# A change to a kernel

A Trainium2 kernel in raw Bass. Each change is traced through the code before it is run; then its result is given, and at the end why.

## The inputs

From the reference program:

~~~python
kernel_name = 'mk_gnn_resnorm_d1_gnn_r64_036fb8'
_drawn_inputs = setup_inputs
def setup_inputs(seed: int=0):
    np.random.seed(seed)
    _w = jnp.asarray
    def _rec_inputs():
        import jax
        import jax.numpy as jnp
        _gk = jax.random.key(seed)
        x = -0.0002117 + 1 * jax.random.normal(jax.random.fold_in(_gk, 1), (50000, 512), jnp.float32)
        _s = jax.random.randint(jax.random.fold_in(_gk, 2), (6250,), 0, 50000, jnp.int32)
        _d = jax.random.randint(jax.random.fold_in(_gk, 3), (6250,), 0, 50000, jnp.int32)
        _loop = jnp.arange(50000, dtype=jnp.int32)
        src = jnp.concatenate([_s, _d, _loop])
        dst = jnp.concatenate([_d, _s, _loop])
        _o = jnp.argsort(dst, stable=True)
        src = src[_o]
        dst = dst[_o]
        return (x, src, dst)
    x, src, dst = _rec_inputs()
    def _L0_gnn_setup():
        import jax, jax.numpy as jnp
        import numpy as np
        N_NODES = 50000
        N_EDGES = 1500000
        D = 512
        LN_EPS = 1e-05
        def _layer_norm(x, gamma, beta):
            mu = jnp.mean(x, axis=-1, keepdims=True)
            var = jnp.mean(jnp.square(x - mu), axis=-1, keepdims=True)
            return (x - mu) * jax.lax.rsqrt(var + LN_EPS) * gamma + beta
        key = jax.random.key(seed)
        ks = jax.random.split(key, 8)
        scale = 1.0 / np.sqrt(D)
        return {'node_feature': jax.random.normal(ks[0], (N_NODES, D), dtype=jnp.float32), 'edge_index': jax.random.randint(ks[1], (2, N_EDGES), 0, N_NODES, dtype=jnp.int32), 'W_l': jax.random.uniform(ks[2], (D, D), jnp.float32, -scale, scale), 'b_l': jnp.zeros((D,), jnp.float32), 'W_r': jax.random.uniform(ks[3], (D, D), jnp.float32, -scale, scale), 'gamma': jnp.ones((D,), jnp.float32), 'beta': jnp.zeros((D,), jnp.float32)}
    _L0_gnn_all = _L0_gnn_setup()
    _L0_gnn_in = {k: v for k, v in _L0_gnn_all.items() if k in ('W_l', 'b_l', 'W_r', 'gamma', 'beta')}
    del _L0_gnn_all
    return {'x': x, 'src': src, 'dst': dst, 'L0_gnn_W_l': _L0_gnn_in['W_l'], 'L0_gnn_b_l': _L0_gnn_in['b_l'], 'L0_gnn_W_r': _L0_gnn_in['W_r'], 'L0_gnn_gamma': _L0_gnn_in['gamma'], 'L0_gnn_beta': _L0_gnn_in['beta']}
def setup_inputs(seed=0):
    import zlib
    import numpy as np
    out = dict(_drawn_inputs(seed))
    spreads = {'L0_gnn_b_l': (0.0, 0.1), 'L0_gnn_gamma': (1.0, 0.2), 'L0_gnn_beta': (0.0, 0.28)}
    factors = {}
    for name, (base, spread) in spreads.items():
        noise = np.random.default_rng([zlib.crc32(name.encode()), seed]).standard_normal(out[name].shape)
        drawn = base * np.exp(spread * noise) if base else spread * noise
        out[name] = jnp.asarray(drawn.astype(out[name].dtype))
    for name, factor in factors.items():
        out[name] = (out[name] * factor).astype(out[name].dtype)
    return out
~~~

## The kernel

This version passes the check below. Parts that the changes do not touch are left out, as marked.

~~~python
import concourse.bass as bass
from concourse import mybir
from contextlib import ExitStack
LANES = 128
PAIR = 2
UNROLL = 6
WINDOW = 128
STRIDE = 120
RUN = WINDOW - STRIDE + 1
FAR = 1 << 20
class Step:
    def __init__(self, at, total, reg=None):
# ... lines 13 to 15 left out
    def exists(self):
        return self.reg is not None or 0 <= self.at < self.total
    def times(self, m, k):
        if self.reg is None:
            return m * self.at + k
        return self.reg * (m * UNROLL) + (m * self.at + k)
    def slot(self, n):
        return self.at % n
# ... lines 24 to 37 left out
def gnn_kernel(nc, x, src, dst, w_l, b_l, w_r, gamma, beta, out):
    f32, f32r, i32 = mybir.dt.float32, mybir.dt.float32r, mybir.dt.int32
    ALU, ACT, AX = mybir.AluOpType, mybir.ActivationFunctionType, mybir.AxisListType
    N, D = x.shape
    E = src.shape[0]
    KC = D // LANES
    EPS = 1e-5
    GROUP = PAIR * LANES
    NG = -(-N // GROUP)
    P = max(p for p in range(1, LANES + 1) if E % p == 0)
    C = E // P
# ... lines 49 to 61 left out
    sums = nc.dram_tensor("pass_b_sums", (N, STATW), f32, kind="Internal").ap()
    table = nc.dram_tensor("sum_table", (SROWS, SUMW), f32, kind="Internal").ap()
    ctx = ExitStack()
    with ctx:
        def sb(name, shape, dt=f32):
            return ctx.enter_context(nc.sbuf_tensor(name, shape, dt))
        def sem(name):
            return ctx.enter_context(nc.semaphore(name))
        wl_hi, wl_lo = sb("wl_hi", [LANES, KC, D], f32r), sb("wl_lo", [LANES, KC, D], f32r)
        wr_hi, wr_lo = sb("wr_hi", [LANES, KC, D], f32r), sb("wr_lo", [LANES, KC, D], f32r)
        ws_hi, ws_lo = sb("ws_hi", [LANES, KC, D], f32r), sb("ws_lo", [LANES, KC, D], f32r)
        bias_l, bias_r, bias_s = sb("bias_l", [LANES, D]), sb("bias_r", [LANES, D]), sb("bias_s", [LANES, D])
        ident, ones = sb("ident", [LANES, LANES]), sb("ones", [LANES, LANES])
        eps1, eps4 = sb("eps1", [LANES, 1]), sb("eps4", [LANES, 1])
        X = sb("x_rows", [LANES, UNROLL, PAIR, D])
        G = sb("src_rows", [LANES, 2, PAIR, D])
        ZX = sb("z_rows", [LANES, 2, PAIR, D])
        ZG = sb("z_src", [LANES, 2, PAIR, D])
        XT = sb("z_T", [LANES, 2, PAIR, D])
        T = sb("sums", [LANES, UNROLL, PAIR, STATW])
        XH, XL = sb("z_T_hi", [LANES, 2, PAIR, D], f32r), sb("z_T_lo", [LANES, 2, PAIR, D], f32r)
        SH, SL = sb("mean_T_hi", [LANES, D], f32r), sb("mean_T_lo", [LANES, D], f32r)
        Y = sb("y_rows", [LANES, 2, PAIR, D])
        O = sb("out_rows", [LANES, 2, PAIR, D])
        SEL = sb("same_dst", [LANES, 2, PAIR, LANES])
# ... lines 87 to 91 left out
        xs, gs, ys = stats("xst", UNROLL), stats("gst"), stats("yst")
# ... lines 93 to 99 left out
        def copy_of_list(i):
            return T[0:P, 2 + i // PAIR, i % PAIR, 0:C]
        e_d, e_s, e_next = (copy_of_list(i).bitcast(i32) for i in range(3))
        e_prev, e_run, e_no = (sb(name, [P, C], i32) for name in ("e_prev", "e_run", "e_no"))
        f_a, f_b, f_v, f_nl = (copy_of_list(i) for i in range(4, 8))
        v_sum = sb("v_sum", [P, 1])
# ... lines 106 to 109 left out
        gcol, bcol = sb("gamma_col", [LANES, KC]), sb("beta_col", [LANES, KC])
        blrow = sb("bl_row", [1, D])
        S2 = sb("sum_rows", [LANES, SUMW])
        bwide = T[:, 1, 0, 0:D].rearrange("p (k c) -> p k c", c=LANES)
        PT = [ctx.enter_context(nc.psum_tensor(f"pT{t}", [LANES, D], f32)) for t in range(PAIR)]
        PS = [ctx.enter_context(nc.psum_tensor(f"pS{t}", [LANES, D], f32)) for t in range(PAIR)]
# ... lines 116 to 124 stand in the diff
        b_ld = [sem(f"b_x_in{i}") for i in range(UNROLL)]
        b_st = [sem(f"b_out_stored{i}") for i in range(2)]
        b_ts = [sem(f"b_sums_stored{i}") for i in range(2)]
        b_bn, b_var, b_sd, b_rs, b_nm = (sem("b_x_" + n) for n in ("bn", "var", "sd", "rs", "nm"))
        b_zn, b_T, b_xt, b_hi, b_lo, b_z = (sem("b_" + n) for n in ("z_rows", "z_T_psum", "z_T", "hi", "lo", "product"))
        b_t, b_y, b_ybn, b_yvar, b_ysd, b_yrs, b_ynm, b_out = (
            sem("b_" + n) for n in ("biased", "y", "y_bn", "y_var", "y_sd", "y_rs", "y_nm", "out"))
        b_stage = sem("b_records_staged")
        b_sc = [sem(f"b_scattered{i}") for i in range(UNROLL)]
        a_idx = [sem(f"a_idx_in{i}") for i in range(UNROLL)]
        a_gx = [sem(f"a_x_gathered{i}") for i in range(UNROLL)]
        a_gg = [sem(f"a_src_gathered{i}") for i in range(UNROLL)]
        a_gt = [sem(f"a_sums_gathered{i}") for i in range(UNROLL)]
        a_st = [sem(f"a_out_scattered{i}") for i in range(2)]
        a_bn, a_var, a_sd, a_rs, a_nm = (sem("a_in_" + n) for n in ("bn", "var", "sd", "rs", "nm"))
        a_prep, a_D, a_sel, a_cnt, a_cnt1, a_rc = (
            sem("a_" + n) for n in ("dst_ready", "dst_psum", "same_dst", "count_psum", "count", "rcount"))
        a_zx, a_zg, a_U, a_hi, a_lo, a_z = (
            sem("a_" + n) for n in ("z_rows", "z_src", "diff_sum_T", "hi", "lo", "product"))
        a_t1, a_y, a_ybn, a_yvar, a_ysd, a_yrs, a_ynm, a_out = (
            sem("a_" + n) for n in ("total", "y", "y_bn", "y_var", "y_sd", "y_rs", "y_nm", "out"))
# ... lines 146 to 151 stand in the diff
        def node_rows(dram, s):
            if s.reg is None:
                base = min(s.at * GROUP, N - GROUP)
                rows = dram[base:base + GROUP, :]
            else:
                rows = dram[bass.ds(s.times(GROUP, 0), GROUP), :]
            return rows.rearrange("(p t) d -> p t d", t=PAIR)
        def windows(s):
            def one(t):
                if s.reg is None:
                    b = s.at * PAIR * STRIDE + t * STRIDE
                    return dense[b:b + WINDOW, :]
                return dense[bass.ds(s.times(PAIR * STRIDE, t * STRIDE), WINDOW), :]
            return [one(t) for t in range(PAIR)]
        def b_done(eng):
            for i in range(2):
                eng.wait_ge(b_st[i], 16 * len(range(i, NG, 2)))
                eng.wait_ge(b_ts[i], 16 * len(range(i, NG, 2)))
        def scatters(i):
            return PER_BODY * (i // UNROLL) + sum(QUOTA[:i % UNROLL]) < C
        def wait_alone(eng, semaphore, value):
            eng.wait_ge(semaphore, value)
            eng.sem_inc(s_passed, 1)
        def when_fast(eng, fast, general):
            eng.wait_ge(s_flag, 1)
            bad = eng.value_load(flag[0:1, 0:1], min_val=0, max_val=4 * E)
            with eng.If(bad == 0):
                fast()
            with eng.Else():
# ... lines 181 to 189 left out
        def TILE_DVE(i, n):
            return i * T_DVE + (C * EDGE_DVE + n)
        def TILE_ACT(i, n):
            return i * T_ACT + (C * EDGE_ACT + n)
        def TILE_PE(i, n):
# ... lines 195 to 209 stand in the diff
            for shifted, k in ((e_next, 1), (e_run, RUN + 1)):
                sp.dma_start(shifted[0:P - 1, :],
                             dst[k:k + (P - 1) * C].rearrange("(p c) -> p c", c=C)).then_inc(s_edges, 16)
                sp.dma_start(shifted[P - 1:P, 0:C - k],
# ... lines 214 to 219 stand in the diff
                sp.dma_start(X[:, s.slot(UNROLL), :, :], node_rows(x, s)).then_inc(b_ld[s.slot(UNROLL)], 16)
            def b_store_sums(s):
                sp.wait_ge(b_t, s.times(PAIR, PAIR))
                if s.at == NG - 1:
                    sp.wait_ge(b_ts[s.plus(-1).slot(2)], s.plus(-1).turn(2, 16, 16))
                sp.dma_start(node_rows(sums, s), T[:, s.slot(2), :, :]).then_inc(b_ts[s.slot(2)], 16)
            def b_store(s):
                sp.wait_ge(b_out, s.times(PAIR, PAIR))
                if s.at == NG - 1:
                    sp.wait_ge(b_st[s.plus(-1).slot(2)], s.plus(-1).turn(2, 16, 16))
                sp.dma_start(node_rows(out, s), O[:, s.slot(2), :, :]).then_inc(b_st[s.slot(2)], 16)
            def a_load(n):
                old = n.plus(-UNROLL)
                if old.exists():
                    for done in (a_gx, a_gg, a_gt):
                        wait_alone(sp, done[n.slot(UNROLL)], n.turn(UNROLL, 16 * PAIR))
                    wait_alone(sp, a_prep, old.times(1, 1))
                for t, rows in enumerate(windows(n)):
                    sp.dma_start(IDX[:, n.slot(UNROLL), t, :], rows).then_inc(a_idx[n.slot(UNROLL)], 16)
            def step_b(s):
# ... lines 240 to 245 left out
                if s.at == NG - 2 and s.reg is None:
                    sp.wait_ge(s_tail, 16)
                    for u in range(UNROLL):
                        sp.wait_ge(b_sc[u], 16 * QUOTA[u] * len([i for i in range(u, NG, UNROLL) if scatters(i)]))
# ... lines 250 to 263 left out
            def general():
                sp.wait_ge(s_setup, 1)
# ... lines 266 to 276 left out
                def tile(i, base):
                    sp.dma_start(X[:, 0, 0, :], x[base, :]).then_inc(g_in, 16)
                    sp.dma_start(S2[:, :], table[base, :]).then_inc(g_in, 16)
                    sp.wait_ge(g_act, TILE_ACT(i, 5))
                    sp.dma_start(out[base, :], O[:, 0, 0, :]).then_inc(g_st, 16)
# ... lines 282 to 287 left out
        def _(pool):
            pool.memset(ident[:, :], 0.0).then_inc(s_id0, 1)
# ... lines 290 to 301 left out
            pool.wait_ge(s_viol, 2)
# ... lines 303 to 318 left out
            def step_b(s):
# ... lines 320 to 322 left out
                if n.exists():
                    for t in range(PAIR):
# ... lines 325 to 327 left out
                        pool.tensor_tensor(XL[:, n.slot(2), t, :], XT[:, n.slot(2), t, :],
                                           XH[:, n.slot(2), t, :].bitcast(f32), ALU.subtract).then_inc(b_lo, 1)
            def gather(to, rows, idx, done):
                pool.indirect_dma_start(out=to, out_offset=None, in_=rows,
                                        in_offset=bass.IndirectOffsetOnAxis(ap=idx, axis=0),
                                        bounds_check=N - 1, oob_is_err=False).then_inc(done, 16)
# ... lines 334 to 340 left out
            def gather_sources(n):
# ... lines 342 to 344 left out
                for t in range(PAIR):
                    gather(G[:, n.slot(2), t, :], x[:, :], IDX[:, q, t, 0:1], a_gg[q])
# ... lines 347 to 353 left out
            def step_a(s):
                n, y = s.plus(4), s.plus(-2)
                if n.exists() and (s.reg is not None or n.at >= EARLY):
                    gather_rows(n)
                    gather_sums(n)
                if y.exists():
                    for t in range(PAIR):
                        wait_alone(pool, a_out, y.times(PAIR, t + 1))
                        pool.indirect_dma_start(
                            out=out[:, :], out_offset=bass.IndirectOffsetOnAxis(ap=NID[:, y.slot(UNROLL), t:t + 1], axis=0),
                            in_=O[:, y.slot(2), t, :], in_offset=None,
                            bounds_check=N - 1, oob_is_err=False).then_inc(a_st[y.slot(2)], 16)
# ... lines 366 to 372 stand in the diff
                    gather_sources(Step(n, NA))
                wait_alone(pool, b_y, NG * PAIR)
                for n in range(EARLY):
                    gather_rows(Step(n, NA))
                b_done(pool)
                for n in range(EARLY):
# ... lines 379 to 385 stand in the diff
                    wait_alone(pool, g_dve, CHUNK_DVE(k, EDGE_DVE))
                    pool.indirect_dma_start(
                        out=table[:, :], out_offset=bass.IndirectOffsetOnAxis(ap=NID[0:P, 0, 0:1], axis=0),
                        in_=S2[0:P, :], in_offset=None, bounds_check=SROWS - 1, oob_is_err=True,
                        compute_op=ALU.add).then_inc(g_add, 16)
            when_fast(pool, fast, general)
        @block.vector
        def _(dve):
            v = nc.vector
            links = [0]
            def link(ins):
                links[0] += 1
                ins.then_inc(s_chain, 1)
                dve.wait_ge(s_chain, links[0])
            v.memset(e_next[:, :], N)
            v.memset(e_prev[:, :], -1)
            v.memset(e_run[:, :], N).then_inc(s_pad, 1)
            v.memset(eps1[:, :], EPS)
            v.memset(eps4[:, :], EPS / 4)
            v.memset(REC[:, :, :], FAR)
            dve.wait_ge(s_edges, 16 * 8)
# ... lines 407 to 423 stand in the diff
            link(v.tensor_scalar(f_a[:, :], f_a[:, :], float(FAR), None, ALU.mult))
            link(v.tensor_tensor(REC[:, 0:C, 2], f_a[:, :], e_d[:, :], ALU.add))
            link(v.tensor_scalar(f_nl[:, :], f_nl[:, :], float(-FAR), float(FAR), ALU.mult, ALU.add))
            link(v.tensor_tensor(f_a[:, :], e_no[:, :], e_d[:, :], ALU.subtract))
            link(v.tensor_tensor(REC[:, 0:C, 3], f_a[:, :], f_nl[:, :], ALU.add))
            v.tensor_copy(lane_no[:, :], IDX[:, 0, 0, 0:1]).then_inc(s_viol, 1)
            dve.wait_ge(s_viol, 2)
            for t in range(PAIR):
                link(v.tensor_scalar(slot_far[:, t:t + 1], lane_no[:, :], float(STRIDE), float(FAR),
                                     ALU.is_ge, ALU.mult))
# ... lines 434 to 465 stand in the diff
            def minus_mean(st, s, rs_done, done):
                dve.wait_ge(rs_done, s.times(1, 1))
                v.scalar_tensor_tensor(out=st[4][:, s.slot(st[6]), :], in0=st[1][:, s.slot(2), :, 0], scalar=-1.0,
                                       in1=st[3][:, s.slot(st[6]), :], op0=ALU.mult, op1=ALU.mult).then_inc(done, 1)
            def y_stats(s, t, y_done, bn_done):
                dve.wait_ge(y_done, s.times(PAIR, t + 1))
                v.bn_stats(ys[0][:, s.slot(2), t, :], Y[:, s.slot(2), t, :]).then_inc(bn_done, 1)
            def y_aggr(s, t, bn_done, var_done):
                wait_alone(dve, bn_done, s.times(PAIR, t + 1))
                v.bn_aggr(ys[1][:, s.slot(2), t, :], ys[0][:, s.slot(2), t, :]).then_inc(var_done, 1)
            def step_b(s):
                n, e = s.plus(3), s.plus(-1)
                slot = s.slot(2)
                def total(t):
                    dve.wait_ge(b_z, s.times(PAIR, t + 1))
                    if s.plus(-2).exists() and t == 0:
                        dve.wait_ge(b_ts[slot], s.turn(2, 16))
                    v.tensor_tensor(T[:, slot, t, 0:D], PZ[slot][t][:, :], bias_s[:, :], ALU.add).then_inc(b_t, 1)
                def rectified(t):
# ... lines 485 to 487 left out
                    v.scalar_tensor_tensor(out=Y[:, slot, t, :], in0=T[:, slot, t, 0:D], scalar=0.0,
                                           in1=X[:, s.slot(UNROLL), t, :], op0=ALU.max, op1=ALU.add).then_inc(b_y, 1)
                def x_stats(t):
# ... lines 491 to 494 left out
                    v.bn_stats(xs[0][:, n.slot(2), t, :], X[:, n.slot(UNROLL), t, :]).then_inc(b_bn, 1)
# ... lines 496 to 515 left out
                if n.exists():
                    for t in range(PAIR):
                        wait_alone(dve, b_bn, n.times(PAIR, t + 1))
                        v.bn_aggr(xs[1][:, n.slot(2), t, :], xs[0][:, n.slot(2), t, :]).then_inc(b_var, 1)
# ... lines 520 to 529 left out
            def step_a(s):
                e, m, n, g = s.plus(-1), s.plus(1), s.plus(2), s.plus(3)
                slot, q = s.slot(2), s.slot(UNROLL)
                def total(t):
# ... lines 534 to 539 left out
                    v.scalar_tensor_tensor(out=Y[:, slot, t, :], in0=PZ[slot][t][:, :], scalar=RC[:, slot, t:t + 1],
                                           in1=T[:, q, t, 0:D], op0=ALU.mult, op1=ALU.add).then_inc(a_t1, 1)
                def rectified(t):
                    dve.wait_ge(a_t1, s.times(PAIR, t + 1))
                    v.scalar_tensor_tensor(out=Y[:, slot, t, :], in0=Y[:, slot, t, :], scalar=0.0,
                                           in1=X[:, q, t, :], op0=ALU.max, op1=ALU.add).then_inc(a_y, 1)
                def same_dst(t):
# ... lines 547 to 549 left out
                    v.tensor_scalar(SEL[:, n.slot(2), t, :], PT[t][:, 0:LANES], DCF[:, n.slot(UNROLL), t:t + 1],
                                    None, ALU.is_equal).then_inc(a_sel, 1)
                def dst_wide():
# ... lines 553 to 562 left out
                    v.tensor_tensor(NID[:, r, :], IDX[:, r, :, 2], slot_far[:, :], ALU.add).then_inc(a_prep, 1)
                def low_part(t):
# ... lines 565 to 567 left out
                    v.tensor_tensor(XL[:, m.slot(2), t, :], PS[t][:, :], XH[:, m.slot(2), t, :].bitcast(f32),
                                    ALU.subtract).then_inc(a_lo, 1)
                def source_stats(t):
# ... lines 571 to 574 left out
                    v.bn_stats(gs[0][:, g.slot(2), t, :], G[:, g.slot(2), t, :]).then_inc(a_bn, 1)
                def source_aggr(t):
                    wait_alone(dve, a_bn, g.times(PAIR, t + 1))
                    v.bn_aggr(gs[1][:, g.slot(2), t, :], gs[0][:, g.slot(2), t, :]).then_inc(a_var, 1)
# ... lines 579 to 584 left out
                if m.exists():
                    dve.wait_ge(a_cnt, m.times(1, 1))
                    v.tensor_scalar(CNT[:, m.slot(2), :], CNT[:, m.slot(2), :], 1.0, None, ALU.add).then_inc(a_cnt1, 1)
# ... lines 588 to 610 left out
                if n.exists():
                    dve.wait_ge(a_sel, n.times(PAIR, PAIR))
                    v.reduce_sum(CNT[:, n.slot(2), :], SEL[:, n.slot(2), :, :], AX.X).then_inc(a_cnt, 1)
# ... lines 614 to 622 left out
                if s.exists():
                    y_aggr(s, 0, a_ybn, a_yvar)
                if s.exists():
                    y_aggr(s, 1, a_ybn, a_yvar)
            def fast():
                run_steps(dve, NG, 5, 2, step_b)
                dve.wait_ge(b_out, NG * PAIR)
                run_steps(dve, NA, 5, 2, step_a)
            def general():
                def count(at):
                    seen = [0]
                    def then(ins):
                        seen[0] += 1
# ... lines 636 to 641 stand in the diff
                    then(v.tensor_copy(DCF[0:P, 0, 0:1], IDX[0:P, 0, 0, 1:2]))
                    then(v.tensor_copy(DB[0:P, 0, 0, 0:P], wide(IDX[0:P, 0, 0, 1:2], P)))
                    dve.wait_ge(g_gat, k * 16 + 16)
                    then(v.bn_stats(gs[0][0:P, 0, 0, :], G[0:P, 0, 0, :]))
                    then(v.bn_aggr(gs[1][0:P, 0, 0, :], gs[0][0:P, 0, 0, :]))
                    dve.wait_ge(g_act, CHUNK_ACT(k, 1))
                    then(v.reciprocal(gs[3][0:P, 0, 0:1], gs[2][0:P, 0, 0:1]))
                    then(v.scalar_tensor_tensor(out=gs[4][0:P, 0, 0:1], in0=gs[1][0:P, 0, 0, 0:1], scalar=-1.0,
                                                in1=gs[3][0:P, 0, 0:1], op0=ALU.mult, op1=ALU.mult))
                    dve.wait_ge(g_pe, CHUNK_PE(k, 1))
                    then(v.tensor_scalar(SEL[0:P, 0, 0, 0:P], PT[0][0:P, 0:P], DCF[0:P, 0, 0:1], None,
                                         ALU.is_equal))
                    then(v.reduce_sum(S2[0:P, D:D + 1], SEL[0:P, 0, 0, 0:P], AX.X))
                    then(v.tensor_tensor(SEL[0:P, 0, 1, 0:P], SEL[0:P, 0, 0, 0:P], earlier[0:P, 0:P], ALU.mult))
                    then(v.reduce_sum(CNT[0:P, 0, 0:1], SEL[0:P, 0, 1, 0:P], AX.X))
                    then(v.tensor_scalar(CNT[0:P, 0, 0:1], CNT[0:P, 0, 0:1], 0.0, None, ALU.is_gt))
                    then(v.tensor_scalar(RC[0:P, 0, 0:1], lane_no[0:P, :], float(N), None, ALU.add))
                    then(v.tensor_tensor(RC[0:P, 0, 0:1], RC[0:P, 0, 0:1], DCF[0:P, 0, 0:1], ALU.subtract))
                    then(v.tensor_tensor(RC[0:P, 0, 0:1], RC[0:P, 0, 0:1], CNT[0:P, 0, 0:1], ALU.mult))
                    then(v.tensor_tensor(NID[0:P, 0, 0:1], RC[0:P, 0, 0:1], DCF[0:P, 0, 0:1], ALU.add))
                    dve.wait_ge(g_pe, CHUNK_PE(k, 2))
                    then(v.tensor_copy(S2[0:P, 0:D], PL[0][0:P, :]))
                    then(v.memset(SEL[0:P, 0, 1, 0:P], 0.0))
                    assert seen[0] == EDGE_DVE
                def tile(i):
# ... lines 667 to 676 left out
                    then(v.scalar_tensor_tensor(out=xs[4][:, 0, 0:1], in0=xs[1][:, 0, 0, 0:1], scalar=-1.0,
                                                in1=xs[3][:, 0, 0:1], op0=ALU.mult, op1=ALU.mult))
                    dve.wait_ge(g_act, TILE_ACT(i, 3))
                    v.tensor_tensor(XL[:, 0, 0, :], PT[0][:, :], XH[:, 0, 0, :].bitcast(f32), ALU.subtract)
                    then(v.tensor_tensor(SL[:, :], PS[0][:, :], SH[:, :].bitcast(f32),
                                         ALU.subtract))
                    dve.wait_ge(g_pe, TILE_PE(i, 2))
                    then(v.tensor_tensor(Y[:, 0, 0, :], PL[0][:, :], bias_r[:, :], ALU.add))
                    then(v.scalar_tensor_tensor(out=Y[:, 0, 0, :], in0=bias_l[:, :], scalar=CNT[:, 0, 1:2],
                                                in1=Y[:, 0, 0, :], op0=ALU.mult, op1=ALU.add))
                    then(v.scalar_tensor_tensor(out=Y[:, 0, 0, :], in0=Y[:, 0, 0, :], scalar=0.0,
                                                in1=X[:, 0, 0, :], op0=ALU.max, op1=ALU.add))
                    then(v.bn_stats(ys[0][:, 0, 0, :], Y[:, 0, 0, :]))
                    then(v.bn_aggr(ys[1][:, 0, 0, :], ys[0][:, 0, 0, :]))
                    dve.wait_ge(g_act, TILE_ACT(i, 4))
                    then(v.reciprocal(ys[3][:, 0, 0:1], ys[2][:, 0, 0:1]))
                    then(v.scalar_tensor_tensor(out=ys[4][:, 0, 0:1], in0=ys[1][:, 0, 0, 0:1], scalar=-1.0,
                                                in1=ys[3][:, 0, 0:1], op0=ALU.mult, op1=ALU.mult))
                    assert seen[0] == T_DVE
                with dve.Fori(0, NT - 1) as i:
                    tile(i)
                tile(NT - 1)
            when_fast(dve, fast, general)
# ... lines 700 to 705 stand in the diff
            def normalized(to, rows, st, slot, t):
                return a.activation(to, rows, ACT.Identity, bias=st[4][:, slot, t:t + 1],
                                    scale=st[3][:, slot, t:t + 1])
            def step_b(s):
                m = s.plus(1)
                if m.exists():
                    for t in range(PAIR):
                        act.wait_ge(b_T, m.times(PAIR, t + 1))
                        if s.plus(-1).exists():
                            act.wait_ge(b_z, s.plus(-1).times(PAIR, t + 1))
# ... lines 716 to 729 stand in the diff
                    act.wait_ge(b_nm, n.times(1, 1))
                    if s.exists():
                        act.wait_ge(b_T, s.times(PAIR, PAIR))
                    for t in range(PAIR):
                        normalized(ZX[:, n.slot(2), t, :], X[:, n.slot(UNROLL), t, :], xs, n.slot(UNROLL),
# ... lines 735 to 744 stand in the diff
                        act.wait_ge(a_st[y.slot(2)], y.turn(2, 16 * PAIR))
                    elif y.at == 0:
# ... lines 747 to 752 stand in the diff
                        if e.exists():
                            act.wait_ge(a_z, e.times(PAIR, t + 1))
                        a.activation(XH[:, m.slot(2), t, :], PS[t][:, :], ACT.Identity).then_inc(a_hi, 1)
                if n.exists():
                    q = n.slot(UNROLL)
# ... lines 758 to 762 left out
                    for t in range(PAIR):
                        normalized(ZG[:, n.slot(2), t, :], G[:, n.slot(2), t, :], gs, n.slot(2), t).then_inc(a_zg, 1)
                        a.activation(ZX[:, n.slot(2), t, :], X[:, q, t, :], ACT.Identity, bias=T[:, q, t, D + 1:D + 2],
                                     scale=T[:, q, t, D:D + 1]).then_inc(a_zx, 1)
            def fast():
                run_steps(act, NG, 5, 2, step_b)
# ... lines 769 to 774 stand in the diff
                                 bias=eps1[0:P, 0:1]).then_inc(g_act, 1)
                    act.wait_ge(g_dve, CHUNK_DVE(k, 6))
                    a.activation(ZG[0:P, 0, 0, :], G[0:P, 0, 0, :], ACT.Identity, bias=gs[4][0:P, 0, 0:1],
                                 scale=gs[3][0:P, 0, 0:1]).then_inc(g_act, 1)
                def tile(i):
                    act.wait_ge(g_dve, TILE_DVE(i, 2))
                    a.activation(xs[2][:, 0, 0:1], xs[1][:, 0, 0, 1:2], ACT.Sqrt, bias=eps1[:, 0:1]).then_inc(g_act, 1)
                    act.wait_ge(g_dve, TILE_DVE(i, 8))
                    normalized(ZX[:, 0, 0, :], X[:, 0, 0, :], xs, 0, 0).then_inc(g_act, 1)
                    act.wait_ge(g_pe, TILE_PE(i, 1))
                    a.activation(XH[:, 0, 0, :], PT[0][:, :], ACT.Identity)
                    a.activation(SH[:, :], PS[0][:, :], ACT.Identity).then_inc(g_act, 1)
                    act.wait_ge(g_dve, TILE_DVE(i, 14))
                    a.activation(ys[2][:, 0, 0:1], ys[1][:, 0, 0, 1:2], ACT.Sqrt, bias=eps4[:, 0:1]).then_inc(g_act, 1)
                    act.wait_ge(g_dve, TILE_DVE(i, 16))
                    normalized(O[:, 0, 0, :], Y[:, 0, 0, :], ys, 0, 0).then_inc(g_act, 1)
# ... lines 791 to 795 left out
        def _(pe):
            m_ = nc.tensor
            def chunk(b, k):
                return b[:, k * LANES:(k + 1) * LANES]
            def product(bank, hi, lo, w_hi, w_lo, wait_hi, wait_lo, start=True, stop=True):
                wait_hi()
                for k in range(KC):
                    m_.matmul(bank, chunk(hi, k), w_hi[:, k, :], start=start and k == 0, stop=False)
                    m_.matmul(bank, chunk(hi, k), w_lo[:, k, :], start=False, stop=False)
                wait_lo()
                for k in range(KC):
                    last = m_.matmul(bank, chunk(lo, k), w_hi[:, k, :], start=False, stop=stop and k == KC - 1)
                return last
# ... lines 809 to 829 stand in the diff
                return last
            def step_b(s):
                n = s.plus(1)
                if n.exists():
                    for t in range(PAIR):
# ... lines 835 to 837 left out
                        transposed(PT[t], ZX[:, n.slot(2), t, :]).then_inc(b_T, 1)
                if s.exists():
                    for t in range(PAIR):
                        if s.plus(-2).exists():
                            pe.wait_ge(b_t, s.plus(-2).times(PAIR, t + 1))
                        product(PZ[s.slot(2)][t][:, :], XH[:, s.slot(2), t, :], XL[:, s.slot(2), t, :], ws_hi, ws_lo,
                                lambda: pe.wait_ge(b_hi, s.times(PAIR, t + 1)),
                                lambda: pe.wait_ge(b_lo, s.times(PAIR, t + 1))).then_inc(b_z, 1)
            def step_a(s):
                m, n, g = s.plus(1), s.plus(2), s.plus(3)
                for t in range(PAIR):
                    if m.exists():
# ... lines 850 to 854 left out
                        for k in range(KC):
                            m_.matmul(chunk(PS[t], k), chunk(ZG[:, m.slot(2), t, :], k),
                                      SEL[:, m.slot(2), t, :], start=True, stop=False)
                            last = m_.matmul(chunk(PS[t], k), chunk(ZX[:, m.slot(2), t, :], k),
                                             SEL[:, m.slot(2), t, :], start=False, stop=True)
                        last.then_inc(a_U, 1)
                    if s.exists():
                        if s.plus(-2).exists():
                            pe.wait_ge(a_t1, s.plus(-2).times(PAIR, t + 1))
                        product(PZ[s.slot(2)][t][:, :], XH[:, s.slot(2), t, :], XL[:, s.slot(2), t, :], wl_hi, wl_lo,
                                lambda: pe.wait_ge(a_hi, s.times(PAIR, t + 1)),
                                lambda: pe.wait_ge(a_lo, s.times(PAIR, t + 1))).then_inc(a_z, 1)
                if g.exists():
                    pe.wait_ge(a_prep, g.times(1, 1))
                    for t in range(PAIR):
                        if n.exists():
                            pe.wait_ge(a_sel, n.times(PAIR, t + 1))
                        m_.transpose(PT[t][:, 0:LANES], DB[:, g.slot(2), t, :], ident[:, :]).then_inc(a_D, 1)
            def fast():
                pe.wait_ge(s_setup, 1)
                run_steps(pe, NG, 5, 2, step_b)
                pe.wait_ge(b_hi, NG * PAIR)
                pe.wait_ge(b_t, NG * PAIR)
# ... lines 878 to 883 stand in the diff
                              start=True, stop=True).then_inc(g_pe, 1)
                    pe.wait_ge(g_dve, CHUNK_DVE(k, 7))
                    pe.wait_ge(g_act, CHUNK_ACT(k, 2))
                    m_.matmul(PL[0][0:P, :], SEL[0:P, 0, 0, 0:P], ZG[0:P, 0, 0, :],
                              start=True, stop=True).then_inc(g_pe, 1)
                def tile(i):
                    pe.wait_ge(g_dve, TILE_DVE(i, 8))
                    pe.wait_ge(g_act, TILE_ACT(i, 2))
                    transposed(PT[0], ZX[:, 0, 0, :])
                    transposed(PS[0], ZG[:, 0, 0, :]).then_inc(g_pe, 1)
                    pe.wait_ge(g_dve, TILE_DVE(i, 9))
                    ready = lambda: None
                    product(PL[0][:, :], XH[:, 0, 0, :], XL[:, 0, 0, :], wr_hi, wr_lo, ready, ready, stop=False)
                    product(PL[0][:, :], SH[:, :], SL[:, :], wl_hi, wl_lo, ready, ready,
# ... lines 898 to 919 left out
~~~

## The check

Each version is built for the chip and then run in the instruction-level simulator with its race detector on. The run must end, and the outputs must be finite and agree with the reference within bounds. A version can fail by a data race, a semaphore race, a deadlock, NaN or inf, wrong values, a read of memory that it has not written, or a refusal by the build. The simulator fills memory that was never written with NaN and refuses most reads of bytes that still belong to an earlier tile. The race detector takes semaphore waits and drains, with what follows from them, as order. Queue order serves between TensorE's matmuls and transposes, except in the row-tile case below; on another engine it does not order a compute instruction's write after an earlier compute instruction's read, whatever the distance. It also counts as data races, when nothing orders them, two engines on one PSUM bank and 32-partition quadrant, reads included; two matmuls from different row tiles of one tiling mode into one bank and quadrant; and two Pool instructions in which different Q7 cores both read or both write the same 16 partitions, the cores being counted from each operand's start partition. A wait on an engine's compute instruction covers its earlier compute instructions. Most reads of SBUF or PSUM bytes last written under another tensor's name are refused, padding included.

## Change 1, to the kernel above

~~~diff
--- before.py
+++ after.py
@@ -116,9 +116,12 @@
         PL = [ctx.enter_context(nc.psum_tensor(f"pL{t}", [LANES, D], f32)) for t in range(PAIR)]
         PR = [ctx.enter_context(nc.psum_tensor(f"pR{t}", [LANES, D], f32)) for t in range(PAIR)]
         PZ = [PL, PR]
+        W_BANKS = (PS + PL, PR + PT[::-1])
         s_w, s_edges, s_small = sem("weights_in"), sem("edges_in"), sem("small_in")
         s_pad, s_id0, s_const = sem("edge_pads_set"), sem("ident_zeroed"), sem("constants_set")
-        s_wT, s_wdone, s_bias, s_setup = sem("weights_T"), sem("weights_split"), sem("bias_psum"), sem("setup_done")
+        s_wT, s_half, s_raw, s_whi, s_wlo = (
+            sem(n) for n in ("weights_T", "gamma_halved", "raw_copied", "weights_hi", "weights_lo"))
+        s_bias, s_setup = sem("bias_psum"), sem("setup_done")
         s_chain, s_viol, s_flagp, s_flag = sem("dve_setup_chain"), sem("violations"), sem("flag_psum"), sem("flag_set")
         s_passed = sem("waits_passed")
         s_tail, s_pool0 = sem("tail_written"), sem("pool_setup_chain")
@@ -146,6 +149,8 @@
         g_zero, g_ld, g_gat, g_add = sem("g_zeroed"), sem("g_edges_in"), sem("g_gathered"), sem("g_added")
         g_dve, g_act, g_pe = sem("g_dve"), sem("g_act"), sem("g_pe")
         g_in, g_st = sem("g_rows_in"), sem("g_stored")
+        g_wT, g_raw, g_whi, g_wlo, g_bias, g_setup = (
+            sem("g_" + n) for n in ("weights_T", "raw_copied", "weights_hi", "weights_lo", "bias_psum", "setup_done"))
         block = ctx.enter_context(nc.Block())
         def wide(ap, n):
             return ap.to_broadcast([ap.shape[0], n])
@@ -195,15 +200,6 @@
             return i * T_PE + (C * EDGE_PE + n)
         @block.sync
         def _(sp):
-            sp.dma_start(G[:, :, :, :].rearrange("p a b d -> p (a b) d"),
-                         w_l.rearrange("(k p) i -> p k i", p=LANES)).then_inc(s_w, 16)
-            sp.dma_start(ZG[:, :, :, :].rearrange("p a b d -> p (a b) d"),
-                         w_r.rearrange("(k p) i -> p k i", p=LANES)).then_inc(s_w, 16)
-            sp.dma_start(gcol[:, :], gamma.rearrange("(k p) -> p k", p=LANES),
-                         allow_slow_non_contiguous=True).then_inc(s_small, 16)
-            sp.dma_start(bcol[:, :], beta.rearrange("(k p) -> p k", p=LANES),
-                         allow_slow_non_contiguous=True).then_inc(s_small, 16)
-            sp.dma_start(blrow[0:1, :], b_l.rearrange("(a d) -> a d", a=1)).then_inc(s_small, 16)
             sp.dma_start(e_d[:, :], dst.rearrange("(p c) -> p c", c=C)).then_inc(s_edges, 16)
             sp.dma_start(e_s[:, :], src.rearrange("(p c) -> p c", c=C)).then_inc(s_edges, 16)
             sp.wait_ge(s_pad, 1)
@@ -214,6 +210,15 @@
                              dst[k + (P - 1) * C:E].rearrange("(p c) -> p c", p=1)).then_inc(s_edges, 16)
             sp.dma_start(e_prev[1:P, :], dst[C - 1:E - 1].rearrange("(p c) -> p c", c=C)).then_inc(s_edges, 16)
             sp.dma_start(e_prev[0:1, 1:C], dst[0:C - 1].rearrange("(p c) -> p c", p=1)).then_inc(s_edges, 16)
+            sp.dma_start(G[:, :, :, :].rearrange("p a b d -> p (a b) d"),
+                         w_l.rearrange("(k p) i -> p k i", p=LANES)).then_inc(s_w, 16)
+            sp.dma_start(ZG[:, :, :, :].rearrange("p a b d -> p (a b) d"),
+                         w_r.rearrange("(k p) i -> p k i", p=LANES)).then_inc(s_w, 16)
+            sp.dma_start(gcol[:, :], gamma.rearrange("(k p) -> p k", p=LANES),
+                         allow_slow_non_contiguous=True).then_inc(s_small, 16)
+            sp.dma_start(bcol[:, :], beta.rearrange("(k p) -> p k", p=LANES),
+                         allow_slow_non_contiguous=True).then_inc(s_small, 16)
+            sp.dma_start(blrow[0:1, :], b_l.rearrange("(a d) -> a d", a=1)).then_inc(s_small, 16)
             def b_load(s):
                 if s.plus(-UNROLL).exists():
                     sp.wait_ge(b_y, s.plus(-UNROLL).times(PAIR, PAIR))
@@ -366,7 +371,7 @@
                 if n.exists() and (s.reg is not None or n.at >= EARLY):
                     gather_sources(n)
             def fast():
-                pool.wait_ge(s_setup, 1)
+                pool.wait_ge(s_viol, 2)
                 run_steps(pool, NG, 5, 2, step_b)
                 for n in range(EARLY):
                     wait_alone(pool, a_idx[n], 16 * PAIR)
@@ -379,7 +384,7 @@
                     gather_sums(Step(n, NA))
                 run_steps(pool, NA, 5, 2, step_a)
             def general():
-                pool.wait_ge(s_setup, 1)
+                pool.wait_ge(g_setup, 1)
                 with pool.Fori(0, C) as k:
                     wait_alone(pool, g_ld, k * 32 + 32)
                     gather(G[0:P, 0, 0, :], x[:, :], IDX[0:P, 0, 0, 0:1], g_gat)
@@ -407,17 +412,16 @@
             dve.wait_ge(s_const, 1)
             link(v.tensor_tensor(f_a[:, :], e_next[:, :], e_d[:, :], ALU.subtract))
             v.tensor_scalar(f_nl[:, :], f_a[:, :], 0.0, None, ALU.is_equal)
-            link(v.tensor_scalar(f_b[:, :], f_a[:, :], 1.0, None, ALU.is_equal))
-            link(v.tensor_tensor(f_v[:, :], f_nl[:, :], f_b[:, :], ALU.add))
-            link(v.tensor_scalar(f_v[:, :], f_v[:, :], -1.0, 1.0, ALU.mult, ALU.add))
-            link(v.tensor_tensor(f_a[:, :], e_s[:, :], e_d[:, :], ALU.not_equal))
-            link(v.tensor_tensor(f_a[:, :], f_a[:, :], f_b[:, :], ALU.mult))
-            link(v.tensor_tensor(f_v[:, :], f_v[:, :], f_a[:, :], ALU.add))
-            link(v.tensor_tensor(f_a[:, :], e_run[:, :], e_d[:, :], ALU.is_equal))
-            link(v.tensor_tensor(f_v[:, :], f_v[:, :], f_a[:, :], ALU.add))
+            link(v.tensor_tensor(f_b[:, :], e_s[:, :], e_d[:, :], ALU.is_equal))
+            link(v.scalar_tensor_tensor(out=f_b[:, :], in0=f_a[:, :], scalar=1.0, in1=f_b[:, :],
+                                        op0=ALU.is_equal, op1=ALU.mult))
+            v.tensor_tensor(f_v[:, :], e_run[:, :], e_d[:, :], ALU.is_equal)
+            link(v.tensor_tensor(f_b[:, :], f_b[:, :], f_nl[:, :], ALU.add))
+            link(v.tensor_tensor(f_v[:, :], f_v[:, :], f_b[:, :], ALU.subtract))
+            link(v.reduce_sum(v_sum[:, :], f_v[:, :], AX.X))
+            link(v.tensor_scalar(v_sum[:, :], v_sum[:, :], float(C), None, ALU.add))
             link(v.tensor_scalar(f_a[0:1, 0:1], e_d[0:1, 0:1], 0.0, None, ALU.not_equal))
-            link(v.tensor_tensor(f_v[0:1, 0:1], f_v[0:1, 0:1], f_a[0:1, 0:1], ALU.add))
-            v.reduce_sum(v_sum[:, :], f_v[:, :], AX.X).then_inc(s_viol, 1)
+            v.tensor_tensor(v_sum[0:1, :], v_sum[0:1, :], f_a[0:1, 0:1], ALU.add).then_inc(s_viol, 1)
             v.tensor_copy(REC[:, 0:C, 0], e_s[:, :])
             v.tensor_copy(REC[:, 0:C, 1], e_d[:, :])
             link(v.tensor_tensor(f_a[:, :], e_prev[:, :], e_d[:, :], ALU.is_equal))
@@ -434,32 +438,20 @@
             dve.wait_ge(s_flagp, 1)
             v.tensor_copy(flag[:, :], PT[0][0:1, 0:1]).then_inc(s_flag, 1)
             dve.wait_ge(s_small, 48)
+            v.tensor_scalar(gcol[:, :], gcol[:, :], 0.5, None, ALU.mult)
             for k in range(KC):
-                v.tensor_copy(bwide[:, k, :], wide(bcol[:, k:k + 1], LANES))
-            link(v.tensor_scalar(gcol[:, :], gcol[:, :], 0.5, None, ALU.mult))
-            raw = (Y, O)
-            scaled = (XT, ZX)
-            for w in range(2):
-                for k in range(KC):
-                    bank = (PS, PL, PR, PT)[k][w]
-                    dve.wait_ge(s_wT, w * KC + k + 1)
-                    v.tensor_copy(raw[w][:, k // PAIR, k % PAIR, :], bank[:, :])
-                    v.tensor_scalar(scaled[w][:, k // PAIR, k % PAIR, :], bank[:, :], gcol[:, k:k + 1], None,
-                                    ALU.mult).then_inc(s_wdone, 1)
-            def flat(b):
-                return b[:, :, :, :].rearrange("p a b d -> p (a b) d")
-            dve.wait_ge(s_wdone, 2 * KC)
-            link(v.tensor_tensor(flat(G), flat(scaled[0]), flat(scaled[1]), ALU.add))
-            for full, hi, lo in ((flat(scaled[0]), wl_hi, wl_lo), (flat(scaled[1]), wr_hi, wr_lo),
-                                 (flat(G), ws_hi, ws_lo)):
-                link(v.tensor_copy(hi[:, :, :], full))
-                v.tensor_tensor(lo[:, :, :], full, hi[:, :, :].bitcast(f32), ALU.subtract)
+                v.tensor_copy(bwide[:, k, :], wide(bcol[:, k:k + 1], LANES)).then_inc(s_half, 1)
+            def low_parts(banks, hi, lo, hi_ready, done, n=0):
+                for k, bank in enumerate(banks):
+                    dve.wait_ge(hi_ready, n + k + 1)
+                    v.scalar_tensor_tensor(out=lo[:, k, :], in0=bank[:, :], scalar=gcol[:, k:k + 1],
+                                           in1=hi[:, k, :].bitcast(f32), op0=ALU.mult,
+                                           op1=ALU.subtract).then_inc(done, 1)
+            dve.wait_ge(s_half, KC)
+            low_parts(W_BANKS[0], ws_hi, ws_lo, s_whi, s_wlo)
+            low_parts(W_BANKS[1], wl_hi, wl_lo, s_whi, s_wlo, KC)
             dve.wait_ge(s_bias, 1)
-            v.tensor_scalar(bias_l[:, :], PS[0][:, :], 0.5, None, ALU.mult)
-            link(v.tensor_scalar(bias_r[:, :], PL[0][:, :], 0.5, None, ALU.mult))
-            v.memset(SEL[:, :, :, :], 0.0)
-            link(v.memset(G[:, :, :, :], 0.0))
-            v.tensor_tensor(bias_s[:, :], bias_l[:, :], bias_r[:, :], ALU.add).then_inc(s_setup, 1)
+            v.tensor_scalar(bias_s[:, :], PS[0][:, :], 0.5, None, ALU.mult).then_inc(s_setup, 1)
             def reciprocal(st, s, sd_ready, done):
                 wait_alone(dve, sd_ready, s.times(1, 1))
                 return v.reciprocal(st[3][:, s.slot(st[6]), :], st[2][:, s.slot(2), :]).then_inc(done, 1)
@@ -636,6 +628,10 @@
                         ins.then_inc(g_dve, 1)
                         wait_alone(dve, g_dve, at(seen[0]))
                     return then, seen
+                low_parts(W_BANKS[0], wr_hi, wr_lo, g_whi, g_wlo)
+                dve.wait_ge(g_bias, 1)
+                v.tensor_scalar(bias_l[:, :], PS[0][:, :], 0.5, None, ALU.mult)
+                v.tensor_scalar(bias_r[:, :], PL[0][:, :], 0.5, None, ALU.mult).then_inc(g_setup, 1)
                 with dve.Fori(0, C) as k:
                     then, seen = count(lambda n: CHUNK_DVE(k, n))
                     dve.wait_ge(g_ld, k * 32 + 32)
@@ -700,6 +696,18 @@
         @block.scalar
         def _(act):
             a = nc.scalar
+            def raw_copies(banks, to, ready, n, done):
+                for k, bank in enumerate(banks):
+                    act.wait_ge(ready, n + k + 1)
+                    a.activation(to[:, k // PAIR, k % PAIR, :], bank[:, :], ACT.Identity).then_inc(done, 1)
+            def high_parts(banks, hi, ready, n, done):
+                for k, bank in enumerate(banks):
+                    act.wait_ge(ready, n + k + 1)
+                    a.activation(hi[:, k, :], bank[:, :], ACT.Identity, scale=gcol[:, k:k + 1]).then_inc(done, 1)
+            raw_copies(W_BANKS[0], Y, s_wT, 0, s_raw)
+            act.wait_ge(s_half, KC)
+            high_parts(W_BANKS[0], ws_hi, s_wT, 0, s_whi)
+            high_parts(W_BANKS[1], wl_hi, s_wT, KC, s_whi)
             def sqrt(sd, mv, slot, eps, ready, value, done):
                 act.wait_ge(ready, value)
                 a.activation(sd[:, slot, :], mv[:, slot, :, 1], ACT.Sqrt, bias=eps[:, 0:1]).then_inc(done, 1)
@@ -716,14 +724,14 @@
                         a.activation(XT[:, m.slot(2), t, :], PT[t][:, :], ACT.Identity).then_inc(b_xt, 1)
                         a.activation(XH[:, m.slot(2), t, :], PT[t][:, :], ACT.Identity).then_inc(b_hi, 1)
                 n, e, y = s.plus(2), s.plus(-1), s.plus(-2)
-                if n.exists():
-                    sqrt(xs[2], xs[1], n.slot(2), eps1, b_var, n.times(PAIR, PAIR), b_sd)
                 if y.exists():
                     act.wait_ge(b_ynm, y.times(1, 1))
                     if y.plus(-2).exists():
                         act.wait_ge(b_st[y.slot(2)], y.turn(2, 16))
                     for t in range(PAIR):
                         normalized(O[:, y.slot(2), t, :], Y[:, y.slot(2), t, :], ys, y.slot(2), t).then_inc(b_out, 1)
+                if n.exists():
+                    sqrt(xs[2], xs[1], n.slot(2), eps1, b_var, n.times(PAIR, PAIR), b_sd)
                 if e.exists():
                     sqrt(ys[2], ys[1], e.slot(2), eps4, b_yvar, e.times(PAIR, PAIR), b_ysd)
                 if n.exists():
@@ -735,10 +743,6 @@
                                    t).then_inc(b_zn, 1)
             def step_a(s):
                 y, e, m, n = s.plus(-2), s.plus(-1), s.plus(1), s.plus(2)
-                if e.exists():
-                    sqrt(ys[2], ys[1], e.slot(2), eps4, a_yvar, e.times(PAIR, PAIR), a_ysd)
-                if n.exists():
-                    sqrt(gs[2], gs[1], n.slot(2), eps1, a_var, n.times(PAIR, PAIR), a_sd)
                 if y.exists():
                     act.wait_ge(a_ynm, y.times(1, 1))
                     if y.plus(-2).exists():
@@ -747,6 +751,10 @@
                         b_done(act)
                     for t in range(PAIR):
                         normalized(O[:, y.slot(2), t, :], Y[:, y.slot(2), t, :], ys, y.slot(2), t).then_inc(a_out, 1)
+                if e.exists():
+                    sqrt(ys[2], ys[1], e.slot(2), eps4, a_yvar, e.times(PAIR, PAIR), a_ysd)
+                if n.exists():
+                    sqrt(gs[2], gs[1], n.slot(2), eps1, a_var, n.times(PAIR, PAIR), a_sd)
                 if m.exists():
                     for t in range(PAIR):
                         act.wait_ge(a_U, m.times(PAIR, t + 1))
@@ -769,6 +777,9 @@
                 act.wait_ge(b_z, NG * PAIR)
                 run_steps(act, NA, 5, 2, step_a)
             def general():
+                high_parts(W_BANKS[0], wr_hi, g_wT, 0, g_whi)
+                raw_copies(W_BANKS[0], O, g_wT, 0, g_raw)
+                raw_copies(W_BANKS[1], Y, g_wT, KC, g_raw)
                 with act.Fori(0, C) as k:
                     act.wait_ge(g_dve, CHUNK_DVE(k, 4))
                     a.activation(gs[2][0:P, 0, 0:1], gs[1][0:P, 0, 0, 1:2], ACT.Sqrt,
@@ -809,21 +820,29 @@
             pe.wait_ge(s_const, 1)
             pe.wait_ge(s_viol, 1)
             m_.matmul(PT[0][0:1, 0:1], v_sum[:, :], ones[0:P, 0:1], start=True, stop=True).then_inc(s_flagp, 1)
+            def bias_row(bank, raw, stop=False):
+                for k in range(KC):
+                    last = m_.matmul(bank, bwide[:, k, :], raw[:, k // PAIR, k % PAIR, :],
+                                     start=k == 0, stop=stop and k == KC - 1)
+                return last
+            def weight(full, o, k):
+                return chunk(full[:, o // PAIR, o % PAIR, :], k)
             pe.wait_ge(s_w, 32)
-            for w, full in enumerate((G, ZG)):
-                for k in range(KC):
-                    bank = (PS, PL, PR, PT)[k][w]
-                    if bank is PT[0]:
-                        pe.wait_ge(s_flag, 1)
-                    for o in range(KC):
-                        last = m_.transpose(chunk(bank, o), chunk(full[:, o // PAIR, o % PAIR, :], k), ident[:, :])
-                    last.then_inc(s_wT, 1)
-            pe.wait_ge(s_wdone, 2 * KC)
-            for k in range(KC):
-                m_.matmul(PS[0][:, :], bwide[:, k, :], Y[:, k // PAIR, k % PAIR, :], start=k == 0, stop=k == KC - 1)
-            for k in range(KC):
-                m_.matmul(PL[0][:, :], bwide[:, k, :], O[:, k // PAIR, k % PAIR, :], start=k == 0, stop=False)
-            m_.matmul(PL[0][:, :], ones[0:1, :], blrow[0:1, :], start=False, stop=True).then_inc(s_bias, 1)
+            for k, bank in enumerate(W_BANKS[0]):
+                for o in range(KC):
+                    m_.matmul(chunk(bank, o), weight(G, o, k), ident[:, :], start=True, stop=False)
+                    last = m_.matmul(chunk(bank, o), weight(ZG, o, k), ident[:, :], start=False, stop=True)
+                last.then_inc(s_wT, 1)
+            pe.wait_ge(s_flag, 1)
+            for k, bank in enumerate(W_BANKS[1]):
+                for o in range(KC):
+                    last = m_.transpose(chunk(bank, o), weight(G, o, k), ident[:, :])
+                last.then_inc(s_wT, 1)
+            pe.wait_ge(s_half, KC)
+            pe.wait_ge(s_raw, KC)
+            pe.wait_ge(s_wlo, KC)
+            bias_row(PS[0][:, :], Y)
+            m_.matmul(PS[0][:, :], ones[0:1, :], blrow[0:1, :], start=False, stop=True).then_inc(s_bias, 1)
             def transposed(bank, rows):
                 for k in range(KC):
                     last = m_.transpose(chunk(bank, k), chunk(rows, k), ident[:, :])
@@ -878,6 +897,17 @@
                 run_steps(pe, NA, 5, 2, step_a)
             def general():
                 pe.wait_ge(s_setup, 1)
+                for banks, full in ((W_BANKS[0], ZG), (W_BANKS[1], G)):
+                    for k, bank in enumerate(banks):
+                        for o in range(KC):
+                            last = m_.transpose(chunk(bank, o), weight(full, o, k), ident[:, :])
+                        last.then_inc(g_wT, 1)
+                pe.wait_ge(g_raw, 2 * KC)
+                pe.wait_ge(g_wlo, KC)
+                bias_row(PL[0][:, :], O)
+                m_.matmul(PL[0][:, :], ones[0:1, :], blrow[0:1, :], start=False, stop=True)
+                bias_row(PS[0][:, :], Y, stop=True).then_inc(g_bias, 1)
+                pe.wait_ge(g_setup, 1)
                 with pe.Fori(0, C) as k:
                     pe.wait_ge(g_dve, CHUNK_DVE(k, 2))
                     m_.matmul(PT[0][0:P, 0:P], DB[0:P, 0, 0, 0:P], ident[0:P, 0:P],
~~~

### Trace

1. Hunks in order.
- Names: `W_BANKS` = ([PS0, PS1, PL0, PL1], [PR0, PR1, PT1, PT0]); `s_wdone` goes; `s_half`, `s_raw`, `s_whi`, `s_wlo` and six `g_` semaphores come.
- SP: the five weight and column loads (G, ZG, gcol, bcol, blrow) move after the edge loads.
- Pool: `fast` waits `s_viol` 2, `general` waits `g_setup`.
- DVE flag chain: rewritten over f_a, f_b, f_v, f_nl, v_sum.
- DVE setup: bwide, gcol, `low_parts`, bias_s; the memsets of SEL and G go.
- DVE general: wr_lo, bias_l, bias_r are formed there.
- ACT: `raw_copies` and `high_parts` in setup; sqrt moves after the O writes in both steps; general gains copies.
- PE: sums of transposes into `W_BANKS[0]`, W_l alone into `W_BANKS[1]`, one bias row; general repeats the rest.

2. SP order. Does `dve.wait_ge(s_edges, 16 * 8)` still count eight? e_d and e_s are 2, the loop over e_next and e_run gives 4, e_prev gives 2, so 128. The SP queue holds only `sp.wait_ge(s_pad, 1)` before the weights, met by three DVE memsets. No cycle. `s_w` reaches 32 and `s_small` 48 as before.

3. Pool's earlier start. Which Pool write could now meet setup reads? The visible ones are XL in `step_b`, which takes XT and XH as inputs, and the gathers into G. XL is not a setup buffer now. G is read by PE transposes in setup; Pool's `gather_sources` comes after `run_steps(pool, NG, 5, 2, step_b)`, and PE's whole `step_b` follows its own setup behind `pe.wait_ge(s_setup, 1)`. The printed code waits `b_y` at NG * PAIR only after the early gathers into G, and the waits before XL are at left-out lines; XT and XH come from ACT after `b_T`, which PE raises after its setup reads. Nothing printed shows a conflict.

4. The memset of G. Gathers use `oob_is_err=False`, so rows with FAR indices keep old bytes. Could those be NaN? The w_l load fills `G` as [128, 4, 512], all 2048 elements per partition, under its own name, so the stale rows are finite. SEL in the fast path is written over [128, 128] per t by `v.tensor_scalar(SEL[:, n.slot(2), t, :], ...)` before `reduce_sum` waits `a_sel`. Both removals close for the fast path.

5. Which path runs? C = 500, P = 125. Nodes have about 0.25 extra incoming edges on average and a final self loop, so the flag should be 0 and `fast` taken. wr, bias_l and bias_r are then not used by any printed fast line.

6. DVE flag chain, values. The old f_v is 1 - nl - one + one*(s != d) + run, that is 1 - nl - one*(s == d) + run. The new one sums run - (one*self + nl) and adds C = 500 to the row sum. These agree. The [0,0] test goes straight into v_sum[0].

7. DVE flag chain, order. `link` waits on the instruction just issued and so covers earlier ones.
- `f_nl` reads f_a without a link; the following linked `f_b` write covers it.
- `f_v = (e_run == e_d)` is unlinked; the next link covers it before the subtraction.
- `reduce_sum`, the `float(C)` add and the `f_a[0:1, 0:1]` write are each linked.
- `v.tensor_tensor(v_sum[0:1, :], v_sum[0:1, :], f_a[0:1, 0:1], ALU.add).then_inc(s_viol, 1)` reads f_a[0,0] and is not linked.

8. Who writes f_a[0,0] next? After that add come `v.tensor_copy(REC[:, 0:C, 0], e_s[:, :])`, `v.tensor_copy(REC[:, 0:C, 1], e_d[:, :])`, then `link(v.tensor_tensor(f_a[:, :], e_prev[:, :], e_d[:, :], ALU.is_equal))`. That writes all of f_a, including partition 0, element 0 (T[0, 4, 0, 0]). Is there a DVE wait between? These lines stand consecutively in the hunk and have none: neither REC copy is linked, and `dve.wait_ge(s_viol, 2)` comes later. The link's own wait follows the write. The last wait before it covers the `f_a[0:1, 0:1]` write, not the add that reads it.

9. Does anything else order them? The check states that queue order on an engine other than TensorE does not order a compute instruction's write after an earlier compute instruction's read, whatever the distance. PE waits `s_viol` 1, but DVE takes nothing back from PE until `s_flagp`, later still. The old version linked its last reader of f_a, `link(v.tensor_tensor(f_v[0:1, 0:1], ..., f_a[0:1, 0:1], ALU.add))`, and the unlinked `reduce_sum` read only f_v, which no printed line rewrites soon. So moving the `s_viol` increment onto the add removed the order. It is a write-after-read race on four bytes.

10. The remaining setup. PE writes PS0 as start then accumulate for each chunk; a later chunk's start clears bits, not data, as the Trainium skill's PSUM page says, and each chunk's pair is finished before the next opens. ACT copies bank k after `s_wT` k + 1 while PE is on a later bank. `high_parts` waits `s_half` 4, which also covers the gcol write issued earlier on DVE. `low_parts` for bank k waits `s_whi`, by when ACT is on the next bank. Its operands are one PSUM tensor, one SBUF scalar and one SBUF tensor, and the PSUM page allows one PSUM tensor input on VectorE.

11. Bias. PE waits `s_half`, `s_raw`, `s_wlo` at 4 before refilling PS0; ACT and DVE are then done with PS0 to PL1. blrow is ready through `s_small` then `s_half`. PS0 holds beta·(W_l + W_r) + b_l, halved into bias_s: the old total. PT0 is refilled only after `s_flag`. `s_setup` follows both low parts, so PE's fast start is covered.

12. ACT reorder. In `step_b` at s, `b_ynm` for y = s - 2 needs that tile's `b_ysd`, raised at ACT step s - 1 where e was s - 2. Moving the sqrt for n behind it creates no visible cycle.

13. Weighing. The one fault found is in straight-line setup code, run on every execution before the flag branch, so it does not depend on schedule or data. Values would likely still be right, but the race detector is expected to report f_a read by the v_sum add against the `e_prev` comparison's write. Nothing earlier was found to stop the build or the run. The forecast is a data race.

Verdict before the run: it fails with a data race (chance of passing: 8 in 100).

### Result

The version failed with a data race.

~~~text
RaceCondition: Single-core race (core 0)
WRITE(sums) without proper synchronization with prior op READ(sums) which is DVE instruction #17, but this WRITE is only synchronized with DVE instructions through #16.
Prior Instruction I-2022 : DVE TensorTensor wait:S[dve_setup_chain]>=8 out=[dt.float32@v_sum_set:[[1, 1], [1, 1]]] in=[dt.float32@v_sum_set:[[1, 1], [1, 1]], dt.float32@sums_set+4112:[[6168, 1], [1, 1]]] op=AluOpType.add  update:S[violations]++1
Current Instruction I-2025 : DVE TensorTensor out=[dt.float32@sums_set+4112:[[6168, 125], [1, 500]]] in=[dt.int32@e_prev_set:[[500, 125], [1, 500]], dt.int32@sums_set+2056:[[6168, 125], [1, 500]]] op=AluOpType.is_equal  update:S[dve_setup_chain]++1
~~~

## Trying a fix

Steps 8 and 9 found this. I-2022, DVE #17, is the `v_sum[0:1, :]` add reading `sums_set+4112`; I-2025 is the `e_prev` comparison writing it, synchronized only through #16. The repair must wait for #17, whose own `s_viol` increment serves.

~~~diff
--- before.py
+++ after.py
@@ -423,4 +423,5 @@
             link(v.tensor_scalar(f_a[0:1, 0:1], e_d[0:1, 0:1], 0.0, None, ALU.not_equal))
             v.tensor_tensor(v_sum[0:1, :], v_sum[0:1, :], f_a[0:1, 0:1], ALU.add).then_inc(s_viol, 1)
+            dve.wait_ge(s_viol, 1)
             v.tensor_copy(REC[:, 0:C, 0], e_s[:, :])
             v.tensor_copy(REC[:, 0:C, 1], e_d[:, :])
~~~

The wait completes the add before `f_a` is rewritten. The only other printed `s_viol` increment, on the `lane_no` copy, follows the wait, so it adds neither a semaphore race nor a cycle; link counts stay. PE's wait for 1 is unaffected. The other unlinked flag operations are covered by later links before their operands change. The main risk is a later fault in the new weight setup or Pool's earlier start, at left-out lines, which the first race hid. Chance of passing: 84 in 100.

The patched version passed the check.

The pass confirms that the wait on `s_viol` cures the race, but not a chip's behaviour, as the patched version was not run on one. The wait also holds back both REC copies, an overlap given up. "The repair must wait for #17" is too strong: a test cell outside `f_a` would also do. `general` needs mending: ACT's `raw_copies(W_BANKS[0], O, ...)` can meet DVE's `low_parts` on one bank.

## Why change 1 failed

The deciding rule comes from the check: on an engine other than TensorE, queue order does not order a compute instruction's write after an earlier compute instruction's read. Before the change the last reader of `f_a` was itself linked.

A chip is likely unharmed. The Trainium skill calls the VectorE queue strict FIFO, and two 500-column copies stand between the one-element read and the write. Its measured same-engine hazard is a read after a write, and this case is a write after a read.

The trace in hindsight. The forecast was right. Step 8 decided it, with step 9 giving the rule, and both hold.

Step 3 rested partly on left-out Pool lines, and step 5 estimated that the flag would be 0 rather than computing it. The failing run leaves steps 10 to 12 undecided. The patched version keeps the new bank layout, the bias row and the moved sqrt calls, so its pass settles those in the simulator, for the path that ran.

The trace named no second fault. In `general`, ACT runs `high_parts(W_BANKS[0], ...)` first, and each of its increments lets DVE's `low_parts` read that bank. ACT's later `raw_copies(W_BANKS[0], ...)` reads the same banks with no wait on DVE, and the check counts two engines' reads of one bank and quadrant as a race. Making the raw copies first, as the setup code does, would order them. If the flag is 0, as step 5 expects, the runs did not reach these lines.

To carry over. When a chain of instructions on an engine other than TensorE is rewritten, find each scratch buffer's new last reader and check that a wait or a drain covers that reader before the buffer's next write, above all where an instruction signals another semaphore instead of the chain's.
